# A change to a kernel

A Trainium2 kernel in raw Bass. Each change is traced through the code before it is run; then its result is given, and at the end why.

## The inputs

From the reference program:

~~~python
kernel_name = 'mk_metaformer_d1_conv_nchw512_r4_27f5c6'
~~~

The reference program's inputs, by name, type and shape:

~~~text
x: float32 [8, 128, 48, 48]
L0_conv_Wq: float32 [128, 128]
L0_conv_bq: float32 [128]
L0_conv_Wkv: float32 [256, 128]
L0_conv_bkv: float32 [256]
L0_ffn_Ins_tk: float32 [1, 16, 128]
L0_ffn_gate_w: float32 [128, 8]
L0_ffn_expert_w: float32 [8, 128, 128]
L0_ffn_expert_b: float32 [8, 128]
L0_ffn_gamma_w: float32 [8, 128]
L0_ffn_beta_w: float32 [8, 128, 128]
L0_ffn_rmod_w: float32 [128, 8]
~~~

## The kernel

This version passes the check below. Parts that the changes do not touch are left out, as marked.

~~~python
from contextlib import ExitStack
import concourse.bass as bass
from concourse import mybir
F32 = mybir.dt.float32
F32R = mybir.dt.float32r
ALU = mybir.AluOpType
ACT = mybir.ActivationFunctionType
AX = mybir.AxisListType.X
IMAGES, CH, TOKENS = 8, 128, 48 * 48
HEADS, HD = 8, 16
EXPERTS, INSTR = 8, 16
T = 128
U = 4
CHUNKS = TOKENS // T
PAR = IMAGES // U
GROUPS = PAR * CHUNKS
PAIRS = HEADS // 2
QUAD = 32
HALF_U = U // 2
BIG = 1.0e30
WEIGHTS = 12
CONSTS = 3 + EXPERTS + 8
SETUP_DVE = 1 + 2 + 1 + 3 + 6 + EXPERTS + 4 + 4
POOL_A = HEADS - 1
POOL_C = 1
POOL_Y = 2 * U
DVE_A = 2
ROUTE = ("logits", "maximum", "ranks", "first rank", "largest", "others", "maximum of others", "sum of exp",
         "equal to it", "its reciprocal", "ranks of others", "softmax", "second rank", "scaled softmax",
         "second largest", "both")
DVE_C = 1 + len(ROUTE)
DVE_Y = 2 * U
class Group:
    def __init__(self, half, par):
        self.half, self.par, self.i = half, par, half * PAR + par
def program(nc, x_d, wq_d, bq_d, wkv_d, bkv_d, ins_d, gate_d, ew_d, eb_d, gamma_d, beta_d, rmod_d, out_d):
    ctx = ExitStack()
    with ctx:
        def sb(name, shape, dtype=F32):
            return ctx.enter_context(nc.sbuf_tensor(name, shape, dtype))
        def ps(name):
            return ctx.enter_context(nc.psum_tensor(name, [128, 512], F32))
        def sem(name):
            return ctx.enter_context(nc.semaphore(name))
        ident = sb("ident", [128, 128])
        tri = sb("tri", [128, T])
        heads_mask = sb("heads_mask", [128, 128])
        parity = sb("parity", [128, 2])
        order = sb("order", [128, U, EXPERTS])
        centre = sb("centre", [128, 128])
        mean_ins = sb("mean_ins", [INSTR, 128])
        minus_half = sb("minus_half", [128, U])
        w_raw = sb("w_raw", [128, 3, 128])
        w_t = sb("w_t", [128, 384])
        w_qkv = sb("w_qkv", [128, 384])
        w_high = sb("w_high", [128, 384], F32R)
        w_low = sb("w_low", [128, 384], F32R)
        b_qkv = sb("b_qkv", [128, 384])
        gate_raw = sb("gate_raw", [128, EXPERTS])
        gate_w = sb("gate_w", [128, EXPERTS])
        rmod = sb("rmod", [128, EXPERTS])
        router_b = sb("router_b", [128, EXPERTS])
        ins = sb("ins", [INSTR, 128])
        ins_mean = sb("ins_mean", [128, 128])
        gamma_raw = sb("gamma_raw", [EXPERTS, 128])
        gamma_t = sb("gamma_t", [128, EXPERTS])
        gamma_all = sb("gamma_all", [128, EXPERTS])
        gamma_col = sb("gamma_col", [EXPERTS, 1])
        beta_raw = sb("beta_raw", [128, EXPERTS, 128])
        beta_t = sb("beta_t", [128, EXPERTS])
        e_bias_raw = sb("e_bias_raw", [EXPERTS, 128])
        e_bias = sb("e_bias", [EXPERTS, 128])
# ... lines 73 to 82 left out
        x_low = sb("x_low", [128, PAR, U, T], F32R)
        bn = sb("bn", [128, U, 6])
        mv1 = sb("mv1", [128, PAR, U, 2])
        ve1 = sb("ve1", [128, U])
        rstd1 = sb("rstd1", [128, PAR, U])
# ... lines 88 to 97 left out
        k_odd = sb("k_odd", [128, PAR, U, T])
        q_t = sb("q_t", [128, PAR, U, T])
        probs = sb("probs", [128, 2, PAIRS, HALF_U, 2, T])
        kv_new = sb("kv_new", [128, U, 128])
        state = sb("state", [128, IMAGES, 128])
        x1 = sb("x1", [128, PAR, U, T])
        x1_high = sb("x1_high", [128, PAR, U, T], F32R)
        x1_low = sb("x1_low", [128, PAR, U, T], F32R)
        bn2 = sb("bn2", [128, U, 6])
        mv2 = sb("mv2", [128, PAR, U, 2])
        ve2 = sb("ve2", [128, U])
        rstd2 = sb("rstd2", [128, PAR, U])
        lg0 = sb("lg0", [128, U, EXPERTS])
        lg = sb("lg", [128, U, EXPERTS])
        lgm = sb("lgm", [128, U, EXPERTS])
        lg2 = sb("lg2", [128, U, EXPERTS])
        top = sb("top", [128, 4, U])
        rank = sb("rank", [128, 2, U, EXPERTS])
        hot = sb("hot", [128, 3, U, EXPERTS])
        pexp = sb("pexp", [128, U, EXPERTS])
        psum_ = sb("psum_", [128, 2, U])
        probs_e = sb("probs_e", [128, 2, U, EXPERTS])
        rank2 = sb("rank2", [128, U, EXPERTS])
        coef = sb("coef", [128, PAR, U, EXPERTS])
        scale = sb("scale", [128, PAR, U, EXPERTS])
# ... lines 123 to 127 left out
        coef3 = sb("coef3", [128, PAR, U, 3 * QUAD], F32R)
        coef_t = sb("coef_t", [3 * QUAD, PAR, U * T], F32R)
        o = sb("o", [128, PAR, U, T])
        big = [ps(f"big{n}") for n in range(4)]
        bank_t = ps("bank_t")
        bank_p = ps("bank_p")
        bank_q = ps("bank_q")
        bank_n = ps("bank_n")
        names = ("consts setup w_loaded setup_pe setup_dve "
                 "xt_done k_first_done x_high_done x_low_done x_res_done stats1_done rstd1_done proj_done qkv_done ex_done feat_done v_pad_done qk_done "
                 "den_done qn_done kt_done k_evac qt_done q_evac "
                 "score_done prob_done kv_done kv_evac state_done inter_done pv_done x1_done "
                 "x1t_done high_done low_done logit_done stats2_done rstd2_done lg_read lgm_done pexp_done coef_done coef_high_done coef_low_done scale_done "
                 "y_done y_one_done y_act_done y_dve_done y_sum_done ct_done ct_evac out_done o_done "
                 "dve_s dve_a dve_c dve_y pool_s pool_a pool_c pool_y").split()
        S = {n: sem(n) for n in names}
        x_loaded = [sem(f"x_loaded{b}") for b in range(PAR)]
        stored = [sem(f"stored{b}") for b in range(PAR)]
        def dram(d, g):
            return d[U * g.par:U * g.par + U, :, bass.ds(g.half * T, T)].rearrange("n p t -> p n t")
        def need(eng, name, count):
            if not isinstance(count, int) or count > 0:
                eng.wait_ge(S[name], count)
        def steps(eng, step):
            def grp(n):
                return Group(n // PAR, n % PAR) if 0 <= n < GROUPS else None
            first, last = 2, CHUNKS - 2
            for k in range(-2, PAR * first):
                step(grp(k + 2), grp(k + 1), grp(k), grp(k - 1), grp(k - 2))
            with eng.Fori(first, last) as t:
                step(Group(t + 1, 0), Group(t, 1), Group(t, 0), Group(t - 1, 1), Group(t - 1, 0))
                step(Group(t + 1, 1), Group(t + 1, 0), Group(t, 1), Group(t, 0), Group(t - 1, 1))
            for k in range(PAR * last, GROUPS + 2):
                step(grp(k + 2), grp(k + 1), grp(k), grp(k - 1), grp(k - 2))
# ... lines 162 to 164 left out
            def load(g):
                need(sp, "xt_done", g.i - PAR + 1)
                need(sp, "x_low_done", g.i - PAR + 1)
                need(sp, "x_res_done", g.i - PAR + 1)
                sp.dma_start(x[:, g.par], dram(x_d, g)).then_inc(x_loaded[g.par], 16)
# ... lines 170 to 182 left out
            def step(s, a, b, c, d):
                if d:
                    need(sp, "o_done", d.i + 1)
                    sp.dma_start(dram(out_d, d), o[:, d.par]).then_inc(stored[d.par], 16)
                if a:
                    ahead = Group(a.half + 1, a.par)
                    if not isinstance(ahead.i, int) or ahead.i < GROUPS:
                        load(ahead)
# ... lines 191 to 194 left out
        def _(pool):
            nc.gpsimd.memset(ident[:], 0.0).then_inc(S["setup"], 1)
            nc.gpsimd.memset(tri[:], 1.0).then_inc(S["setup"], 1)
            nc.gpsimd.memset(heads_mask[:], 1.0).then_inc(S["setup"], 1)
            pool.wait_ge(S["setup"], 3)
            nc.gpsimd.affine_select(out=ident[:], in_=ident[:], compare_op=ALU.not_equal, fill=1.0, base=0,
                                    pattern=[[-1, 128]], channel_multiplier=1).then_inc(S["consts"], 1)
# ... lines 202 to 204 left out
            nc.gpsimd.affine_select(out=blocks, in_=blocks, compare_op=ALU.is_ge, fill=0.0, base=0,
                                    pattern=[[-HD, HEADS], [0, HD]], channel_multiplier=1).then_inc(S["setup"], 1)
            pool.wait_ge(S["setup"], 4)
            nc.gpsimd.affine_select(out=blocks, in_=blocks, compare_op=ALU.is_ge, fill=0.0, base=HD - 1,
                                    pattern=[[HD, HEADS], [0, HD]], channel_multiplier=-1).then_inc(S["consts"], 1)
# ... lines 210 to 219 left out
            pool.wait_ge(S["consts"], CONSTS)
            def deviation(done, n, mv, ve, eps_, out, inner, count):
                need(pool, done, n + 1)
                nc.gpsimd.tensor_tensor(ve[:], mv[:, :, 1], eps_, ALU.add).then_inc(S[inner], 1)
                need(pool, inner, count)
                return nc.gpsimd.tensor_tensor(out, ve[:], minus_half[:], ALU.pow)
            def step(s, a, b, c, d):
                if c:
                    p, n = c.par, c.i
                    need(pool, "scale_done", n - 1)
                    deviation("stats2_done", n, mv2[:, p], ve2, eps[:, 1], rstd2[:, p], "pool_c", POOL_C * n + 1)\
                        .then_inc(S["rstd2_done"], 1)
                if d:
                    sum_experts(d, 3)
                if c:
# ... lines 235 to 237 left out
                    nc.gpsimd.tensor_tensor(x1_low[:, p], x1[:, p], x1_high[:, p].bitcast(F32), ALU.subtract)\
                        .then_inc(S["low_done"], 1)
                if a:
                    p, n = a.par, a.i
# ... lines 242 to 252 left out
                    nc.gpsimd.tensor_tensor(qk[:], k_sum[:].rearrange("p u h d -> p u (h d)"),
                                            feat[:, p, :, 0:128], ALU.mult).then_inc(S["qk_done"], 1)
                if c:
                    need(pool, "coef_high_done", c.i + 1)
                    nc.gpsimd.tensor_tensor(coef3[:, c.par, :, QUAD:QUAD + EXPERTS], coef[:, c.par],
                                            coef3[:, c.par, :, 0:EXPERTS].bitcast(F32), ALU.subtract)\
                        .then_inc(S["coef_low_done"], 1)
                if s:
                    need(pool, "x_high_done", s.i + 1)
# ... lines 262 to 301 left out
        def _(act):
            def exponentials(a, h):
                need(act, "qkv_done", U * a.i + HALF_U * (h + 1))
                need(act, "feat_done", 2 * (a.i - 1) + h + 1)
                nc.scalar.activation(ex[:, 2 * h:2 * h + 2], qkv[:, a.par, 2 * h:2 * h + 2, 0:256], ACT.Exp,
                                     bias=-1.0).then_inc(S["ex_done"], 1)
            def expert_products(c, u):
                n, s = c.i, u % 2
                need(act, "y_done", 2 * (U * n + u) + 2)
                need(act, "y_dve_done", U * n + u - 1)
                nc.scalar.activation(y_one[:, s], big[2 * s + 1][:, 0:128], ACT.Copy,
                                     scale=scale[:, c.par, u, 4:5]).then_inc(S["y_one_done"], 1)
                need(act, "y_sum_done", U * n + u - 1)
                for e in range(4):
                    last = nc.scalar.activation(y_act[:, s, e], big[2 * s][:, 128 * e:128 * e + 128], ACT.Copy,
                                                scale=scale[:, c.par, u, e:e + 1])
                last.then_inc(S["y_act_done"], 1)
            def step(s, a, b, c, d):
                if c:
                    need(act, "x1_done", c.i + 1)
                    need(act, "y_done", 8 * (c.i - 1))
                    nc.scalar.activation(x1_high[:, c.par], x1[:, c.par], ACT.Copy).then_inc(S["high_done"], 1)
                if a:
                    act.wait_ge(x_loaded[a.par], 16 * (a.half + 1))
                    need(act, "x1_done", a.i - 1)
                    nc.scalar.activation(x_res[:, a.par], x[:, a.par], ACT.Copy).then_inc(S["x_res_done"], 1)
                if b:
                    p = b.par
                    need(act, "qkv_done", U * (b.i + 1))
                    need(act, "pv_done", 2 * (b.i - 1))
                    for e in range(2):
                        v = qkv[:, p, :, 256:384].rearrange("p u (g e d) -> p u g e d", e=2, d=HD)[:, :, :, e]
                        nc.scalar.activation(v_pad[:, p, :, e::2, HD * e:HD * e + HD], v, ACT.Copy)\
                            .then_inc(S["v_pad_done"], 1)
                if a:
                    exponentials(a, 0)
                if c:
                    need(act, "lgm_done", c.i + 1)
                    need(act, "coef_done", c.i)
                    nc.scalar.activation(pexp[:], lgm[:], ACT.Exp).then_inc(S["pexp_done"], 1)
                if a:
                    exponentials(a, 1)
                    need(act, "feat_done", 2 * (a.i + 1))
                    need(act, "qk_done", a.i)
                    nc.scalar.activation(k_sum[:, :, 0], feat[:, a.par, :, 128:128 + HD], ACT.Copy)\
                        .then_inc(S["k_first_done"], 1)
                if a:
                    p, n = a.par, a.i
                    need(act, "kt_done", n + 1)
                    need(act, "score_done", 8 * (n - 1))
                    for e, dst in ((0, k_even), (1, k_odd)):
                        nc.scalar.activation(dst[:, p].rearrange("p u t -> p (u t)"), bank_t[:], ACT.Copy,
                                             scale=parity[:, e:e + 1]).then_inc(S["k_evac"], 1)
                if s:
                    act.wait_ge(x_loaded[s.par], 16 * (s.half + 1))
                    need(act, "proj_done", U * (s.i - 1))
                    nc.scalar.activation(x_high[:, s.par], x[:, s.par], ACT.Copy).then_inc(S["x_high_done"], 1)
                if c:
                    need(act, "coef_done", c.i + 1)
                    need(act, "ct_done", c.i - 1)
                    nc.scalar.activation(
                        coef3[:, c.par].rearrange("p u (s e) -> p u s e", e=QUAD)[:, :, 0::2, 0:EXPERTS],
                        coef[:, c.par].unsqueeze(2).broadcast_to([128, U, 2, EXPERTS]), ACT.Copy)\
                        .then_inc(S["coef_high_done"], 1)
                    need(act, "scale_done", c.i + 1)
                    expert_products(c, 0)
                    expert_products(c, 1)
                if a:
                    need(act, "qt_done", a.i + 1)
                    need(act, "inter_done", a.i - 1)
                    nc.scalar.activation(q_t[:, a.par].rearrange("p u t -> p (u t)"), bank_q[:], ACT.Copy)\
                        .then_inc(S["q_evac"], 1)
                if c:
                    expert_products(c, 2)
                    need(act, "ct_done", c.i + 1)
                    need(act, "out_done", c.i - 1)
                    nc.scalar.activation(coef_t[:, c.par], bank_p[0:3 * QUAD, :], ACT.Copy).then_inc(S["ct_evac"], 1)
                    expert_products(c, 3)
            act.wait_ge(S["setup_dve"], SETUP_DVE)
            steps(act, step)
        @block.vector
        def _(dve):
            done = [0]
            def setup(instruction):
                instruction.then_inc(S["setup_dve"], 1)
                done[0] += 1
            tt, stt = nc.vector.tensor_tensor, nc.vector.scalar_tensor_tensor
            dve.wait_ge(S["consts"], CONSTS)
            setup(nc.vector.tensor_scalar(centre[:], ident[:], -1.0 / CH, None, ALU.add))
            for e in range(2):
                first = heads_mask[:].rearrange("p (g e d) -> p e g d", e=2, d=HD)[:, e, :, 0]
                setup(nc.vector.reduce_sum(parity[:, e:e + 1], first, axis=AX))
            dve.wait_ge(S["w_loaded"], 16 * WEIGHTS)
            setup(nc.vector.tensor_scalar(b_qkv[:, 0:256], b_qkv[:, 0:256], 1.0, None, ALU.add))
            dve.wait_ge(S["setup_pe"], 1)
            setup(nc.vector.tensor_copy(w_t[:], bank_t[:, 0:384]))
            setup(nc.vector.tensor_copy(gamma_t[:], bank_p[:, 0:EXPERTS]))
            setup(nc.vector.tensor_copy(ins_mean[:], bank_q[:, 0:128]))
            dve.wait_ge(S["setup_pe"], 2)
            setup(nc.vector.tensor_copy(w_qkv[:], bank_t[:, 0:384]))
            setup(nc.vector.tensor_copy(gate_w[:], bank_p[:, 0:EXPERTS]))
            setup(nc.vector.tensor_copy(gamma_all[:], bank_q[:, 0:EXPERTS]))
            setup(nc.vector.tensor_copy(router_b[:], bank_n[:, 0:EXPERTS]))
            setup(nc.vector.tensor_copy(beta_t[:], big[2][:, 0:EXPERTS]))
            setup(nc.vector.tensor_copy(gamma_col[:], big[3][0:EXPERTS, 0:1]))
            dve.wait_ge(S["setup_dve"], done[0])
            for e in range(EXPERTS):
                setup(nc.vector.tensor_scalar(e_w[:, e], big[e // 4][:, 128 * (e % 4):128 * (e % 4) + 128],
                                              gamma_all[:, e:e + 1], None, ALU.mult))
            dve.wait_ge(S["setup_dve"], done[0])
            setup(nc.vector.tensor_copy(e_high[:], e_w[:]))
            setup(nc.vector.tensor_copy(w_high[:], w_qkv[:]))
            dve.wait_ge(S["setup_dve"], done[0])
            setup(tt(w_low[:], w_qkv[:], w_high[:].bitcast(F32), ALU.subtract))
            setup(tt(e_low[:], e_w[:], e_high[:].bitcast(F32), ALU.subtract))
            dve.wait_ge(S["setup_pe"], 3)
            setup(stt(e_bias[:], e_bias_raw[:], gamma_col[:], bank_t[0:EXPERTS, 0:128], ALU.mult, ALU.add))
            dve.wait_ge(S["setup_dve"], done[0])
            for n in range(2):
                setup(nc.vector.tensor_copy(e_bias3[QUAD * n:QUAD * n + EXPERTS], e_bias[:]))
            dve.wait_ge(S["setup_dve"], done[0])
            setup(tt(e_bias3[2 * QUAD:2 * QUAD + EXPERTS], e_bias[:], e_bias3[0:EXPERTS].bitcast(F32),
                     ALU.subtract))
            assert done[0] == SETUP_DVE
            dve.wait_ge(S["setup_dve"], SETUP_DVE)
            def stats(bank, parts, out, chain, count):
                for u in range(U):
                    last = nc.vector.bn_stats(parts[:, u], bank[:, T * u:T * u + T])
                last.then_inc(S[chain], 1)
                need(dve, chain, count)
                nc.vector.memset(pause[:], 0.0)
                for u in range(U):
                    last = nc.vector.bn_aggr(out[:, u], parts[:, u])
                return last
            def causal(b, half, pairs):
                need(dve, "pv_done", 2 * (b.i - 1) + half + 1)
                for g in pairs:
                    need(dve, "score_done", 8 * b.i + 4 * half + g + 1)
                    tt(probs[:, half, g].rearrange("p u e t -> p (u e) t"),
                       big[g][:].rearrange("p (n t) -> p n t", t=T),
                       tri[:].unsqueeze(1).broadcast_to([128, 2 * HALF_U, T]), ALU.mult).then_inc(S["prob_done"], 1)
            def project(a, u):
                need(dve, "proj_done", U * a.i + u + 1)
                stt(qkv[:, a.par, u], (bank_p, bank_q)[u % 2][:, 0:384], rstd1[:, a.par, u:u + 1], b_qkv[:],
                    ALU.mult, ALU.add).then_inc(S["qkv_done"], 1)
            def features(a, h):
                need(dve, "ex_done", 2 * a.i + h + 1)
                stt(feat[:, a.par, 2 * h:2 * h + 2], ex[:, 2 * h:2 * h + 2], 1.0,
                    qkv[:, a.par, 2 * h:2 * h + 2, 0:256], ALU.min, ALU.max).then_inc(S["feat_done"], 1)
            def per_token(v):
                return v.unsqueeze(2).broadcast_to([128, U, EXPERTS])
            def route(c, name):
                p, n = c.par, c.i
                def after(earlier):
                    need(dve, "dve_c", DVE_C * n + 1 + ROUTE.index(earlier) + 1)
                if name == "product":
                    need(dve, "logit_done", n + 1)
                    need(dve, "rstd2_done", n + 1)
                    i = tt(lg0[:], bank_t[:, 0:U * EXPERTS].rearrange("p (u e) -> p u e", u=U),
                           per_token(rstd2[:, p]), ALU.mult)
                    i.then_inc(S["lg_read"], 1)
                    return
                elif name == "logits":
                    need(dve, "lg_read", n + 1)
                    i = tt(lg[:], lg0[:], router_b[:].unsqueeze(1).broadcast_to([128, U, EXPERTS]), ALU.add)
                elif name == "maximum":
                    after("logits")
                    i = nc.vector.reduce_max(top[:, 0], lg[:], axis=AX)
                elif name == "under":
                    after("maximum")
                    need(dve, "pexp_done", n)
                    i = tt(lgm[:], lg[:], per_token(top[:, 0]), ALU.subtract)
                    i.then_inc(S["lgm_done"], 1)
                    return
                elif name == "ranks":
                    need(dve, "lgm_done", n + 1)
                    i = stt(rank[:, 0], lgm[:], 0.0, order[:], ALU.is_ge, ALU.mult)
                elif name == "first rank":
                    after("ranks")
                    i = nc.vector.reduce_max(top[:, 1], rank[:, 0], axis=AX)
                elif name == "largest":
                    after("first rank")
                    i = tt(hot[:, 0], rank[:, 0], per_token(top[:, 1]), ALU.is_equal)
                elif name == "others":
                    after("largest")
                    i = stt(lg2[:], hot[:, 0], -BIG, lgm[:], ALU.mult, ALU.add)
                elif name == "maximum of others":
                    after("others")
                    i = nc.vector.reduce_max(top[:, 2], lg2[:], axis=AX)
                elif name == "equal to it":
                    after("maximum of others")
# ... lines 493 to 517 left out
                elif name == "scale":
                    after("both")
                    need(dve, "y_act_done", U * (n - 1))
                    tt(scale[:, p], probs_e[:, 1], hot[:, 2], ALU.mult).then_inc(S["scale_done"], 1)
                    return
                elif name == "coef":
                    need(dve, "coef_low_done", n - 1)
                    tt(coef[:, p], probs_e[:, 0], hot[:, 2], ALU.mult).then_inc(S["coef_done"], 1)
                    return
                i.then_inc(S["dve_c"], 1)
            def weigh(c, u, e, count):
                s = u % 2
                out = big[2 * s + 1][:, 128 * (e + 1):128 * (e + 1) + 128]
# ... lines 531 to 540 left out
                stt(y_dve[:, s], out, w, so_far, ALU.mult, ALU.add)\
                    .then_inc(S["y_dve_done" if e == 2 else "dve_y"], 1)
            def weigh_two(c):
                for e in range(3):
                    for u in range(2):
                        weigh(c, u, e, 2 * (e - 1) + u + 1)
            def routing(c, *names):
                for name in names:
                    route(c, name)
            def residual(d):
                need(dve, "out_done", d.i + 1)
                if not isinstance(d.half, int) or d.half > 0:
                    dve.wait_ge(stored[d.par], 16 * d.half)
                tt(o[:, d.par].rearrange("p u t -> p (u t)"), bank_q[:],
                   x1[:, d.par].rearrange("p u t -> p (u t)"), ALU.add).then_inc(S["o_done"], 1)
            def denominators(a):
                need(dve, "qk_done", a.i + 1)
                nc.vector.reduce_sum(den[:], qk[:].rearrange("p u (h d) -> p u h d", d=HD), axis=AX)\
                    .then_inc(S["dve_a"], 1)
                need(dve, "dve_a", DVE_A * a.i + 1)
                nc.vector.tensor_scalar(den[:], den[:], 1e-10, None, ALU.add).then_inc(S["dve_a"], 1)
                need(dve, "dve_a", DVE_A * a.i + 2)
                need(dve, "qn_done", a.i)
                nc.vector.reciprocal(rden[:], den[:]).then_inc(S["den_done"], 1)
            def key_values(b):
                need(dve, "kv_done", b.i + 1)
                need(dve, "state_done", b.i)
                tt(kv_new[:], bank_p[:].rearrange("p (u d) -> p u d", u=U),
                   heads_mask[:].unsqueeze(1).broadcast_to([128, U, 128]), ALU.mult).then_inc(S["kv_evac"], 1)
            def attention(b):
                need(dve, "pv_done", 2 * (b.i + 1))
                need(dve, "x_res_done", b.i + 1)
                need(dve, "y_done", 8 * (b.i - 1))
                tt(x1[:, b.par].rearrange("p u t -> p (u t)"), bank_n[:],
                   x_res[:, b.par].rearrange("p u t -> p (u t)"), ALU.add).then_inc(S["x1_done"], 1)
            def step(s, a, b, c, d):
                if b:
                    causal(b, 0, (0,))
                if a:
                    need(dve, "rstd1_done", a.i + 1)
                    need(dve, "kv_done", a.i - 1)
                    need(dve, "v_pad_done", 2 * (a.i - 1))
                    project(a, 0)
                if c:
                    need(dve, "x1t_done", c.i + 1)
                    stats(bank_n, bn2, mv2[:, c.par], "dve_c", DVE_C * c.i + 1).then_inc(S["stats2_done"], 1)
                if b:
                    causal(b, 0, (1,))
                if a:
                    project(a, 1)
                if b:
                    causal(b, 0, (2,))
                if a:
                    need(dve, "qn_done", a.i - 1)
                    features(a, 0)
                    project(a, 2)
                if b:
                    causal(b, 0, (3,))
# ... lines 599 to 602 left out
                if c:
                    routing(c, "logits", "maximum", "under")
                if c:
                    routing(c, "ranks")
# ... lines 607 to 625 left out
                if c:
                    routing(c, "both", "scale", "coef")
                if d:
                    residual(d)
                if b:
                    causal(b, 1, (3,))
                if a:
                    denominators(a)
                if c:
                    weigh_two(c)
                if s:
                    need(dve, "xt_done", s.i + 1)
                    stats(bank_t, bn, mv1[:, s.par], "dve_s", s.i + 1).then_inc(S["stats1_done"], 1)
                if b:
                    attention(b)
                if c:
                    weigh(c, 2, 0, None)
                    weigh(c, 2, 1, 5)
                    weigh(c, 3, 0, None)
                    weigh(c, 2, 2, 6)
                    weigh(c, 3, 1, 7)
                    weigh(c, 3, 2, 8)
            steps(dve, step)
        @block.tensor
        def _(pe):
            mm, transpose = nc.tensor.matmul, nc.tensor.transpose
            pe.wait_ge(S["consts"], CONSTS)
            pe.wait_ge(S["w_loaded"], 16 * WEIGHTS)
            for n in range(3):
                transpose(bank_t[:, 128 * n:128 * n + 128], w_raw[:, n], ident[:])
            transpose(bank_p[:, 0:EXPERTS], gamma_raw[:], ident[0:EXPERTS, 0:EXPERTS])
            mm(bank_q[:, 0:128], ins[:], mean_ins[:], start=True, stop=True).then_inc(S["setup_pe"], 1)
            pe.wait_ge(S["setup_dve"], 7)
            mm(bank_t[:, 0:384], centre[:], w_t[:], start=True, stop=True)
            mm(bank_p[:, 0:EXPERTS], centre[:], gate_raw[:], start=True, stop=True)
            mm(bank_q[:, 0:EXPERTS], ins_mean[:], gamma_t[:], start=True, stop=True)
            mm(bank_n[:, 0:EXPERTS], ins_mean[:], rmod[:], start=True, stop=True)
            for n in range(2):
                mm(big[n][:], centre[:], e_raw[:, 4 * n:4 * n + 4], start=True, stop=True)
            for e in range(EXPERTS):
                mm(big[2][:, e:e + 1], beta_raw[:, e], ins_mean[:, 0:1], start=True, stop=True)
            mm(big[3][0:EXPERTS, 0:1], gamma_t[:], ins_mean[:, 0:1], start=True, stop=True)\
                .then_inc(S["setup_pe"], 1)
            pe.wait_ge(S["setup_dve"], SETUP_DVE - 4)
            transpose(bank_t[0:EXPERTS, 0:128], beta_t[:], ident[:]).then_inc(S["setup_pe"], 1)
            pe.wait_ge(S["setup_dve"], SETUP_DVE)
            def scores(b, half, g):
                p = b.par
                if half == 0:
                    need(pe, "y_dve_done" if g % 2 else "y_act_done", U * (b.i - 1) - 1 + g // 2)
                    need(pe, "prob_done", 8 * b.i)
                else:
                    need(pe, "prob_done", 8 * b.i + g + 1)
                rows = slice(32 * g, 32 * g + 32)
                for v in range(HALF_U):
                    u = HALF_U * half + v
                    for e, k in ((0, k_even), (1, k_odd)):
                        at = T * (2 * v + e)
                        last = mm(big[g][:, at:at + T], k[rows, p, u], q_t[rows, p, u], start=True, stop=True)
                last.then_inc(S["score_done"], 1)
            def values(b, half):
                p = b.par
                need(pe, "prob_done", 8 * b.i + 4 * (half + 1))
                for v in range(HALF_U):
                    u = HALF_U * half + v
                    for e in range(2):
                        for g in range(PAIRS):
                            last = mm(bank_n[32 * g:32 * g + 32, T * u:T * u + T], v_pad[:, p, u, 2 * g + e],
                                      probs[:, half, g, v, e], start=False, stop=(e == 1), skip_group_check=True)
                last.then_inc(S["pv_done"], 1)
            def project(a, u):
                out = (bank_p, bank_q)[u % 2][:, 0:384]
                mm(out, x_high[:, a.par, u], w_high[:], start=True, stop=False)
                mm(out, x_high[:, a.par, u], w_low[:], start=False, stop=False)
                mm(out, x_low[:, a.par, u], w_high[:], start=False, stop=True).then_inc(S["proj_done"], 1)
            def experts(b, c, u, half):
                bank = 2 * (u % 2) + half
                if b and u < 2:
                    need(pe, "prob_done", 8 * b.i + 4 + bank + 1)
                else:
                    need(pe, "y_dve_done" if half else "y_act_done", U * c.i + u - 1)
                w = slice(4 * half, 4 * half + 4)
                mm(big[bank][:], x1_high[:, c.par, u], e_high[:, w], start=True, stop=False)
                mm(big[bank][:], x1_high[:, c.par, u], e_low[:, w], start=False, stop=False)
                mm(big[bank][:], x1_low[:, c.par, u], e_high[:, w], start=False, stop=True)\
                    .then_inc(S["y_done"], 1)
            def x_transposed(s):
                pe.wait_ge(x_loaded[s.par], 16 * (s.half + 1))
                need(pe, "k_evac", 2 * s.i)
                for u in range(U):
                    last = transpose(bank_t[:, T * u:T * u + T], x[:, s.par, u], ident[:])
                last.then_inc(S["xt_done"], 1)
            def x1_transposed(c):
                need(pe, "x1_done", c.i + 1)
                for u in range(U):
                    last = transpose(bank_n[:, T * u:T * u + T], x1[:, c.par, u], ident[:])
                last.then_inc(S["x1t_done"], 1)
            def logits(a, c):
                if a:
                    need(pe, "stats1_done", a.i + 1)
                else:
                    need(pe, "lg_read", c.i)
                for u in range(U):
                    last = mm(bank_t[:, EXPERTS * u:EXPERTS * (u + 1)], x1[:, c.par, u], gate_w[:],
                              start=True, stop=True)
                last.then_inc(S["logit_done"], 1)
            def k_transposed(a, c):
                need(pe, "feat_done", 2 * (a.i + 1))
                if c:
                    need(pe, "lg_read", c.i + 1)
                for u in range(U):
                    last = transpose(bank_t[:, T * u:T * u + T], feat[:, a.par, u, 128:256], ident[:])
                last.then_inc(S["kt_done"], 1)
            def q_transposed(a, d):
                need(pe, "qn_done", a.i + 1)
                need(pe, "qkv_done", U * (a.i + 1))
                if d:
                    need(pe, "o_done", d.i + 1)
                for u in range(U):
                    last = transpose(bank_q[:, T * u:T * u + T], qn[:, u], ident[:])
                last.then_inc(S["qt_done"], 1)
            def output(a, b, d):
# ... lines 748 to 752 left out
                elif not b:
                    need(pe, "o_done", n)
                mm(bank_q[:], e_bias3[:], coef_t[:, p], start=True, stop=False, skip_group_check=True)
                for u in range(U):
                    last = mm(bank_q[:, T * u:T * u + T], y[:, p, u], ident[:], start=False, stop=(u == U - 1),
                              is_transpose=True, skip_group_check=True)
                last.then_inc(S["out_done"], 1)
            def key_values(a, b, c):
                p = b.par
                if a:
                    need(pe, "qkv_done", U * a.i + 3)
                elif c:
                    need(pe, "ct_evac", c.i)
                for u in range(U):
                    last = mm(bank_p[:, 128 * u:128 * u + 128], feat[:, p, u, 128:256], qkv[:, p, u, 256:384],
                              start=True, stop=True)
                last.then_inc(S["kv_done"], 1)
            def from_state(b, c):
                p, n = b.par, b.i
                if c:
                    need(pe, "stats2_done", c.i + 1)
                need(pe, "state_done", n - 1)
                for u in range(U):
                    last = mm(bank_n[:, T * u:T * u + T], state[:, U * p + u], q_t[:, p, u],
                              start=(u == 0), stop=False, skip_group_check=True)
                last.then_inc(S["inter_done"], 1)
                need(pe, "v_pad_done", 2 * (n + 1))
            def coef_transposed(b, c):
                need(pe, "coef_low_done", c.i + 1)
                if b:
                    need(pe, "kv_evac", b.i + 1)
                else:
                    need(pe, "ct_evac", c.i)
                for u in range(U):
                    last = transpose(bank_p[0:3 * QUAD, T * u:T * u + T], coef3[:, c.par, u].bitcast(F32), ident[:])
                last.then_inc(S["ct_done"], 1)
            def step(s, a, b, c, d):
# ... lines 790 to 792 left out
                for g in range(PAIRS):
                    if b:
                        scores(b, 0, g)
                    if a:
                        if g == 0:
                            need(pe, "x_low_done", a.i + 1)
                            need(pe, "kv_evac", a.i - 1)
                            need(pe, "ct_evac", a.i - 2)
                        elif g == 1:
                            need(pe, "q_evac", a.i)
                        else:
                            need(pe, "qkv_done", U * a.i + g - 1)
                        project(a, g)
                    if c and g == 0:
                        x1_transposed(c)
                    if c and g == 1:
                        logits(a, c)
                if b:
                    from_state(b, c)
                    scores(b, 1, 0)
                    values(b, 0)
                    scores(b, 1, 1)
                    key_values(a, b, c)
                    scores(b, 1, 2)
                if a:
                    k_transposed(a, c)
                if d:
                    output(a, b, d)
                if b:
                    scores(b, 1, 3)
                if c:
                    need(pe, "low_done", c.i + 1)
                    experts(b, c, 0, 0)
                    experts(b, c, 0, 1)
# ... lines 827 to 842 left out
_NAMES = ["x", "L0_conv_Wq", "L0_conv_bq", "L0_conv_Wkv", "L0_conv_bkv", "L0_ffn_Ins_tk", "L0_ffn_gate_w",
          "L0_ffn_expert_w", "L0_ffn_expert_b", "L0_ffn_gamma_w", "L0_ffn_beta_w", "L0_ffn_rmod_w"]
def kernel(**inputs):
# ... lines 846 to 850 left out
    for name in _NAMES:
# ... lines 852 to 855 left out
        args.append(nc.dram_tensor("in_" + name, a.shape, mybir.dt.from_np(a.dtype), kind="ExternalInput").ap())
    out = nc.dram_tensor("out", (IMAGES, CH, TOKENS), F32, kind="ExternalOutput").ap()
# ... lines 858 to 861 left out
~~~

## The check

Each version is built for the chip and then run in the instruction-level simulator with its race detector on. The run must end, and the outputs must be finite and agree with the reference within bounds. A version can fail by a data race, a semaphore race, a deadlock, NaN or inf, wrong values, a read of memory that it has not written, or a refusal by the build. The simulator fills memory that was never written with NaN and refuses most reads of bytes that still belong to an earlier tile.

## Change 1, to the kernel above

~~~diff
--- before.py
+++ after.py
@@ -15,12 +15,14 @@
 PAR = IMAGES // U
 GROUPS = PAR * CHUNKS
 PAIRS = HEADS // 2
+WIDE = T + EXPERTS
+IN_N = 3
 QUAD = 32
 HALF_U = U // 2
 BIG = 1.0e30
 WEIGHTS = 12
 CONSTS = 3 + EXPERTS + 8
-SETUP_DVE = 1 + 2 + 1 + 3 + 6 + EXPERTS + 4 + 4
+SETUP_DVE = 1 + 2 + 1 + 3 + 7 + EXPERTS + 4 + 4
 POOL_A = HEADS - 1
 POOL_C = 1
 POOL_Y = 2 * U
@@ -57,7 +59,7 @@
         w_low = sb("w_low", [128, 384], F32R)
         b_qkv = sb("b_qkv", [128, 384])
         gate_raw = sb("gate_raw", [128, EXPERTS])
-        gate_w = sb("gate_w", [128, EXPERTS])
+        id_gate = sb("id_gate", [128, WIDE])
         rmod = sb("rmod", [128, EXPERTS])
         router_b = sb("router_b", [128, EXPERTS])
         ins = sb("ins", [INSTR, 128])
@@ -107,6 +109,7 @@
         mv2 = sb("mv2", [128, PAR, U, 2])
         ve2 = sb("ve2", [128, U])
         rstd2 = sb("rstd2", [128, PAR, U])
+        lg_raw = sb("lg_raw", [128, U, EXPERTS])
         lg0 = sb("lg0", [128, U, EXPERTS])
         lg = sb("lg", [128, U, EXPERTS])
         lgm = sb("lgm", [128, U, EXPERTS])
@@ -137,7 +140,7 @@
                  "xt_done k_first_done x_high_done x_low_done x_res_done stats1_done rstd1_done proj_done qkv_done ex_done feat_done v_pad_done qk_done "
                  "den_done qn_done kt_done k_evac qt_done q_evac "
                  "score_done prob_done kv_done kv_evac state_done inter_done pv_done x1_done "
-                 "x1t_done high_done low_done logit_done stats2_done rstd2_done lg_read lgm_done pexp_done coef_done coef_high_done coef_low_done scale_done "
+                 "x1t_done high_done low_done lg_raw_done stats2_done rstd2_done lg_read lgm_done pexp_done coef_done coef_high_done coef_low_done scale_done "
                  "y_done y_one_done y_act_done y_dve_done y_sum_done ct_done ct_evac out_done o_done "
                  "dve_s dve_a dve_c dve_y pool_s pool_a pool_c pool_y").split()
         S = {n: sem(n) for n in names}
@@ -333,6 +336,13 @@
                         v = qkv[:, p, :, 256:384].rearrange("p u (g e d) -> p u g e d", e=2, d=HD)[:, :, :, e]
                         nc.scalar.activation(v_pad[:, p, :, e::2, HD * e:HD * e + HD], v, ACT.Copy)\
                             .then_inc(S["v_pad_done"], 1)
+                if c:
+                    need(act, "stats2_done", c.i + 1)
+                    need(act, "lg_read", c.i)
+                    wide = bank_n[:, 0:WIDE * IN_N].rearrange("p (u t) -> p u t", t=WIDE)
+                    nc.scalar.activation(lg_raw[:, 0:IN_N], wide[:, :, T:WIDE], ACT.Copy)\
+                        .then_inc(S["lg_raw_done"], 1)
+                    nc.scalar.activation(lg_raw[:, IN_N], bank_t[:, T:WIDE], ACT.Copy).then_inc(S["lg_raw_done"], 1)
                 if a:
                     exponentials(a, 0)
                 if c:
@@ -399,7 +409,8 @@
             setup(nc.vector.tensor_copy(ins_mean[:], bank_q[:, 0:128]))
             dve.wait_ge(S["setup_pe"], 2)
             setup(nc.vector.tensor_copy(w_qkv[:], bank_t[:, 0:384]))
-            setup(nc.vector.tensor_copy(gate_w[:], bank_p[:, 0:EXPERTS]))
+            setup(nc.vector.tensor_copy(id_gate[:, T:WIDE], bank_p[:, 0:EXPERTS]))
+            setup(nc.vector.tensor_copy(id_gate[:, 0:T], ident[:]))
             setup(nc.vector.tensor_copy(gamma_all[:], bank_q[:, 0:EXPERTS]))
             setup(nc.vector.tensor_copy(router_b[:], bank_n[:, 0:EXPERTS]))
             setup(nc.vector.tensor_copy(beta_t[:], big[2][:, 0:EXPERTS]))
@@ -424,9 +435,9 @@
                      ALU.subtract))
             assert done[0] == SETUP_DVE
             dve.wait_ge(S["setup_dve"], SETUP_DVE)
-            def stats(bank, parts, out, chain, count):
-                for u in range(U):
-                    last = nc.vector.bn_stats(parts[:, u], bank[:, T * u:T * u + T])
+            def stats(units, parts, out, chain, count):
+                for u in range(U):
+                    last = nc.vector.bn_stats(parts[:, u], units[u])
                 last.then_inc(S[chain], 1)
                 need(dve, chain, count)
                 nc.vector.memset(pause[:], 0.0)
@@ -455,10 +466,9 @@
                 def after(earlier):
                     need(dve, "dve_c", DVE_C * n + 1 + ROUTE.index(earlier) + 1)
                 if name == "product":
-                    need(dve, "logit_done", n + 1)
+                    need(dve, "lg_raw_done", 2 * (n + 1))
                     need(dve, "rstd2_done", n + 1)
-                    i = tt(lg0[:], bank_t[:, 0:U * EXPERTS].rearrange("p (u e) -> p u e", u=U),
-                           per_token(rstd2[:, p]), ALU.mult)
+                    i = tt(lg0[:], lg_raw[:], per_token(rstd2[:, p]), ALU.mult)
                     i.then_inc(S["lg_read"], 1)
                     return
                 elif name == "logits":
@@ -583,7 +593,8 @@
                     project(a, 0)
                 if c:
                     need(dve, "x1t_done", c.i + 1)
-                    stats(bank_n, bn2, mv2[:, c.par], "dve_c", DVE_C * c.i + 1).then_inc(S["stats2_done"], 1)
+                    units = [bank_n[:, WIDE * u:WIDE * u + T] for u in range(IN_N)] + [bank_t[:, 0:T]]
+                    stats(units, bn2, mv2[:, c.par], "dve_c", DVE_C * c.i + 1).then_inc(S["stats2_done"], 1)
                 if b:
                     causal(b, 0, (1,))
                 if a:
@@ -635,7 +646,7 @@
                     weigh_two(c)
                 if s:
                     need(dve, "xt_done", s.i + 1)
-                    stats(bank_t, bn, mv1[:, s.par], "dve_s", s.i + 1).then_inc(S["stats1_done"], 1)
+                    stats([bank_t[:, T * u:T * u + T] for u in range(U)], bn, mv1[:, s.par], "dve_s", s.i + 1).then_inc(S["stats1_done"], 1)
                 if b:
                     attention(b)
                 if c:
@@ -715,24 +726,20 @@
                 for u in range(U):
                     last = transpose(bank_t[:, T * u:T * u + T], x[:, s.par, u], ident[:])
                 last.then_inc(S["xt_done"], 1)
-            def x1_transposed(c):
+            def x1_transposed(a, c):
                 need(pe, "x1_done", c.i + 1)
-                for u in range(U):
-                    last = transpose(bank_n[:, T * u:T * u + T], x1[:, c.par, u], ident[:])
-                last.then_inc(S["x1t_done"], 1)
-            def logits(a, c):
                 if a:
                     need(pe, "stats1_done", a.i + 1)
                 else:
-                    need(pe, "lg_read", c.i)
-                for u in range(U):
-                    last = mm(bank_t[:, EXPERTS * u:EXPERTS * (u + 1)], x1[:, c.par, u], gate_w[:],
-                              start=True, stop=True)
-                last.then_inc(S["logit_done"], 1)
+                    need(pe, "lg_raw_done", 2 * c.i)
+                for u in range(U):
+                    out = bank_n[:, WIDE * u:WIDE * (u + 1)] if u < IN_N else bank_t[:, 0:WIDE]
+                    last = mm(out, x1[:, c.par, u], id_gate[:], start=True, stop=True)
+                last.then_inc(S["x1t_done"], 1)
             def k_transposed(a, c):
                 need(pe, "feat_done", 2 * (a.i + 1))
                 if c:
-                    need(pe, "lg_read", c.i + 1)
+                    need(pe, "lg_raw_done", 2 * (c.i + 1))
                 for u in range(U):
                     last = transpose(bank_t[:, T * u:T * u + T], feat[:, a.par, u, 128:256], ident[:])
                 last.then_inc(S["kt_done"], 1)
@@ -770,7 +777,7 @@
             def from_state(b, c):
                 p, n = b.par, b.i
                 if c:
-                    need(pe, "stats2_done", c.i + 1)
+                    need(pe, "lg_raw_done", 2 * c.i + 1)
                 need(pe, "state_done", n - 1)
                 for u in range(U):
                     last = mm(bank_n[:, T * u:T * u + T], state[:, U * p + u], q_t[:, p, u],
@@ -804,9 +811,7 @@
                             need(pe, "qkv_done", U * a.i + g - 1)
                         project(a, g)
                     if c and g == 0:
-                        x1_transposed(c)
-                    if c and g == 1:
-                        logits(a, c)
+                        x1_transposed(a, c)
                 if b:
                     from_state(b, c)
                     scores(b, 1, 0)
~~~

### Trace

1. The hunks in order.
- Constants: `WIDE = 136`, `IN_N = 3`; `SETUP_DVE` goes from 29 to 30.
- `gate_w` [128,8] becomes `id_gate` [128,136].
- New SBUF tensor `lg_raw` [128,4,8].
- Semaphore `logit_done` is replaced by `lg_raw_done`.
- ACT: two new copies, from `bank_n` (three units) and `bank_t` (one unit) into `lg_raw`.
- DVE setup: two copies fill `id_gate`.
- `stats` takes a list of PSUM slices; both callers change.
- `product` reads `lg_raw` instead of `bank_t`.
- PE: `x1_transposed(a, c)` now does four matmuls against `id_gate`, and `logits` is removed; the waits in `k_transposed` and `from_state` move to `lg_raw_done`.

2. Setup counts. The DVE increments are 1 (centre), 2 (parity), 1 (b_qkv), 3 (w_t, gamma_t, ins_mean), 7, 8 (e_w), 2+2, then 1+2+1, which is 30 and equals the constant. PE's first wait, for 7, is met after `ins_mean`, as intended. PE's `SETUP_DVE - 4` is 26, which is everything before the `e_bias` operation. The literal waits still fit.

3. Who writes `id_gate`? Columns 128:136 come from `bank_p[:, 0:EXPERTS]` after `setup_pe` 2. Columns 0:128 come from `ident`, which DVE may read after `dve.wait_ge(S["consts"], CONSTS)`. The halves are disjoint. PE waits for all 30 before its first step. Every byte is written before the first read.

4. Arithmetic and bounds. `mm(out, x1[:, c.par, u], id_gate[:])` computes x1ᵀ·[I | gate]: token-major x1 in 0:128 and logits in 128:136. Both operands are fp32 in SBUF with 128 partitions. Outputs are `bank_n` 0:136, 136:272, 272:408 and `bank_t` 0:136. All lie below 512 columns, so no output crosses a bank. Each has `start=True`, which per the Trainium skill's PSUM page clears written-bits over the bank but not data. Units 1 and 2 therefore leave unit 0's data alone. No later matmul adds to these outputs.

5. Does the accumulation that follows in `bank_n` see stale bits? `from_state` opens with `start=(u == 0)`, clearing the bank. Units 1 to 3 then find clear bits and overwrite, and `values` adds afterwards. The bits left by the 136-wide outputs are gone. Closed by `start=(u == 0)`.

6. ACT operands. `wide` is [128,3,136]; `wide[:, :, T:WIDE]` is [128,3,8], matching `lg_raw[:, 0:3]`. `bank_t[:, 128:136]` is [128,8], matching `lg_raw[:, 3]`. ACT may read PSUM and write SBUF. DVE's `tt(lg0, lg_raw, per_token(...))` has [128,4,8] on all sides, in the former (u, e) order.

7. First trip with c: k=1, so s=3, a=2, b=1, c=0. PE issues `scores(b,0,0)`, `project(a,0)`, then waits `x1_done` 1 and `stats1_done` 3. DVE emits `stats1_done` for s=2 in step k=0, before `attention` of b=0 gives `x1_done` 1. The earlier wait on `stats1_done` adds no delay that `x1_done` did not already impose.

8. DVE and ACT in that trip. DVE does `causal(b,0,(0,))`, `project(a,0)`, waits `x1t_done` 1, runs the four `bn_stats` and aggregates to `stats2_done` 1. ACT has passed x1_high, x_res and v_pad (`qkv_done` 8, from the earlier step), and waits `stats2_done` 1. Its `lg_read` count is 0, so that wait is skipped. It copies, bringing `lg_raw_done` to 2. `product` waits 2 and `rstd2_done` 1.

9. Could a cycle close? ACT's new wait sits before `exponentials(a, 0)`, which needs `qkv_done` 10, that is `project(a, 1)`. DVE issues that after `stats`. So `stats2_done` is upstream of what ACT already needed. What precedes `stats2_done` on DVE includes `score_done`, `proj_done` and `x1t_done`. On PE these need, among others, `prob_done`, `y_act_done` U*(b.i-1)-1, `ct_evac` a.i-2 and `kv_evac` a.i-1, all met by earlier steps. `from_state` waits `lg_raw_done` 1 after the four projections. PE's `project(a,3)` needs `qkv_done` 10, and DVE's two projections up to that need nothing behind `from_state`. `features(a,0)` waits for ACT's exponentials, which follow the raw copy on ACT; that copy's own waits are on the earlier `stats` and on `lg_read` c.i, which the previous group's `product` meets. No cycle appears in the printed lines.

10. `bank_n` overwrite. ACT reads columns up to 408; the next writer is `from_state`, waiting `2 * c.i + 1`. Before group c the count is 2*c.i, and the first new increment is the `bank_n` copy. The Trainium skill's TensorE page calls ACT a strict FIFO, so the `bank_t` copy cannot supply that increment first. DVE's statistics reads are covered, because ACT waited on `stats2_done`. At c=17 the value is 35: 34 earlier plus the `bank_n` copy.

11. `bank_n` before the new matmuls. `x1_done` c.i+1 comes from `attention`, which read the bank. ACT's raw read for group c-1 was closed one step earlier by `from_state(b=c)`. Both readers are ordered.

12. `bank_t` while a exists. The last contents are x transposed for s=a, released by `stats1_done` a.i+1. That transpose waited `k_evac` 2*s.i, covering earlier evacuations. After the new matmul, `k_transposed` waits `2 * (c.i + 1)`, so both copies are done before `bank_t` is rewritten. DVE's read of unit 3 precedes them through `stats2_done`.

13. `bank_t` in the tail. At k=35, a is absent, b=35, c=34. The last contents are k for group 35, read by ACT into `k_even` and `k_odd`. The new wait is only `lg_raw_done` 68, which on its face says nothing of `k_evac` 72. ACT issues group 33's raw copies in step 34 before those evacuations, so this count does not cover them. However, `scores(b, 0, 0)` is issued first and reads both k tensors of group 35. Its `k_evac` wait is not in `scores`, so it must be in left-out lines 790 to 792 at the head of the PE step; the unchanged kernel reads `k_even` there. The old `logits` relied on the same position after a score. At k=36, c=35, `lg_raw_done` 70 covers group 34's reads and no k transpose intervenes.

14. Bank collisions. While ACT copies from `bank_n` or `bank_t`, DVE has finished its reads of both for this group, and in a step with s its next `bank_t` read waits for `xt_done`, downstream of k evacuation. PE may write `bank_n` during ACT's second copy, which is another bank. While PE writes `bank_t`, neither reader is active.

15. Reuse of SBUF. `lg_raw` is rewritten by ACT after `lg_read` c.i, incremented by the DVE instruction that reads it. `x1` is rewritten by `attention` after `y_done` 8*(b.i-1). PE issues the new matmuls before the experts of the same group, and matmuls complete in program order, so that count covers them. `lg0` remains on DVE as before.

16. Removed names. `gate_w`, `logit_done` and `logits(` do not remain in printed code. The partly left-out routing lines are not shown; `"product"` keeps its name. `stats` for s receives the four former 128-column slices of `bank_t`. SBUF growth is about 640 bytes per partition; PSUM stays at eight banks.

17. Weighing. Precision: identity times fp32 x1 adds only zeros, and logits use the same operands. The riskiest new access is the four-unit write into `bank_t` in the tail, closed by the k evacuation that `scores(b, 0, 0)` must already have awaited. The next is ACT's read of `bank_n`, closed by `need(pe, "lg_raw_done", 2 * c.i + 1)`. The version is expected to pass.

Verdict before the run: it passes the check (chance of passing: 87 in 100).

### Result

The version passed the check.

## Why change 1 passed

A near version failed with a data race:

~~~text
PsumBankConflict: PSUM bank conflict (core 0): Activation READ(bank_n) and the earlier DVE READ(bank_n) both use PSUM bank 7, partitions 0-31, and nothing orders them: the earlier instruction is DVE instruction #90 and engine Activation is only synchronized with DVE instructions through #85.
Prior Instruction I-2032 : DVE BNStats out=[dt.float32@bn2_set+12:[[24, 128], [1, 6]]] in=[dt.float32@bank_n_set+272:[[512, 128], [1, 128]]] 
Current Instruction I-1077 : ACT Activation wait:S[x1t_done]>=1 out=[dt.float32@lg_raw_set:[[32, 128], [1, 24]]] in=[dt.float32@bank_n_set+128:[[512, 128], [136, 3], [1, 8]], 0, 1, 0] func=ActivationFunctionType.Copy  update:S[lg_raw_done]++1
~~~

From that version to this one:

~~~diff
--- before.py
+++ after.py
@@ -338,5 +338,5 @@
                             .then_inc(S["v_pad_done"], 1)
                 if c:
-                    need(act, "x1t_done", c.i + 1)
+                    need(act, "stats2_done", c.i + 1)
                     need(act, "lg_read", c.i)
                     wide = bank_n[:, 0:WIDE * IN_N].rearrange("p (u t) -> p u t", t=WIDE)
@@ -741,5 +741,4 @@
                 if c:
                     need(pe, "lg_raw_done", 2 * (c.i + 1))
-                    need(pe, "stats2_done", c.i + 1)
                 for u in range(U):
                     last = transpose(bank_t[:, T * u:T * u + T], feat[:, a.par, u, 128:256], ident[:])
@@ -779,5 +778,4 @@
                 p, n = b.par, b.i
                 if c:
-                    need(pe, "stats2_done", c.i + 1)
                     need(pe, "lg_raw_done", 2 * c.i + 1)
                 need(pe, "state_done", n - 1)
~~~

The easiest place to break is the pair of readers of `bank_n`. DVE's first three `bn_stats` start on `x1t_done`, and ACT's raw copy reads the logit columns of the same bank. Disjoint columns do not help: the Trainium skill's PSUM page lists ScalarE-read with VectorE-read on one bank and quadrant as a collision. The passing version keeps them apart with `need(act, "stats2_done", c.i + 1)`, since that count rises only after the last `bn_aggr`.

The near version had `need(act, "x1t_done", c.i + 1)` there. Both readers were then released by the same matmuls. The message pairs I-1077, waiting `S[x1t_done]>=1`, with I-2032, the `BNStats` at `bank_n_set+272`, which is unit 2 (2 × 136). ACT was synchronized with DVE only through #85, while that read is #90.

The repaired wait also covers the two PE waits that were dropped. `lg_raw_done` now follows `stats2_done`, so `need(pe, "lg_raw_done", 2 * c.i + 1)` holds `from_state` behind both readers of `bank_n`. Likewise `2 * (c.i + 1)` holds `k_transposed` behind DVE's unit 3 read and ACT's copy in `bank_t`.

On a chip. No chip run of this version is shown, and a pass in the simulator leaves that open.

The trace in hindsight. The forecast was right. Step 14 decided it: "DVE has finished its reads of both for this group", resting on ACT's `stats2_done` wait from step 8. Steps 10 and 12 carried that order on to PE.

Step 17 is false in "the four-unit write into `bank_t` in the tail": with `IN_N = 3`, only unit 3 goes to `bank_t`, columns 0:136, and three units go to `bank_n`. It also ranked that access above the ACT read of `bank_n`, where the near version actually failed.

Step 13 rested on a `k_evac` wait inferred in left-out lines; the run reported no fault there. The result also settles, for the simulator, the cycle doubt of step 9 and the precision doubt of step 17.

To carry over. When a second engine starts reading columns of a PSUM bank that another engine already reads, check that its wait is on the first reader's completion and not merely on the producer's. Where waits are then dropped downstream, check that the remaining semaphore follows both readers.
